# A change to a kernel

A Trainium2 kernel in raw Bass. Each change is traced through the code before it is run; then its result is given, and at the end why.

## The inputs

The reference program's inputs, by name, type and shape:

~~~text
x: float32 [32, 32, 256]
itok_B_1_198: int32 [32]
itok_B_0_7: int32 [32]
L0_cond_weights: float32 [200, 32, 32]
L0_ffn_ln1_w: float32 [256]
L0_ffn_ln2_w: float32 [256]
L0_ffn_wq: float32 [256, 2048]
L0_ffn_wk: float32 [256, 512]
L0_ffn_wv: float32 [256, 512]
L0_ffn_wo: float32 [2048, 256]
L0_ffn_gate_w: float32 [32, 256]
L0_ffn_bias_e: float32 [32]
L0_ffn_weg: float32 [32, 256, 128]
L0_ffn_weu: float32 [32, 256, 128]
L0_ffn_wed: float32 [32, 128, 256]
L0_ffn_wsg: float32 [256, 128]
L0_ffn_wsu: float32 [256, 128]
L0_ffn_wsd: float32 [128, 256]
L1_cond_weights: float32 [8, 32, 32]
L1_ffn_U: float32 [8, 256, 64]
L1_ffn_V: float32 [8, 64, 256]
L1_ffn_W1: float32 [256, 256]
L1_ffn_b1: float32 [256]
L1_ffn_W2: float32 [256, 8]
L1_ffn_b2: float32 [8]
~~~

## The kernel

This version passes the check below. Parts that the changes do not touch are left out, as marked.

~~~python
import numpy as np
import concourse.bass as bass
from concourse import mybir
from contextlib import ExitStack
B, S, H = 32, 32, 256
TOK = B * S
P = 128
NT = TOK // P
BT = P // S
HC = H // P
HQ, HKV, D = 16, 4, 128
GQ = HQ // HKV
NPAIR = HKV // 2
FR = D // 2
NC = 2
CT = NT // NC
CW = TOK // NC
E, K, I = 32, 4, 128
NSUB = 8
R = 64
KR = NSUB * R
MOE_TILES = TOK * K // P + E
EPS = 1e-6
NORM_MIN = 1e-12
THETA = 10000.0
SM_SCALE = float(1.0 / np.sqrt(np.float32(D)))
MASKED = float(-1e9 * np.sqrt(D))
RSQRT_SEED = 1597463007.0
C_IDENT = 0
C_COS = C_IDENT + P
C_SIN = C_COS + S
C_MASK = C_SIN + 2 * S
C_TRI = C_MASK + S
C_IOTA = C_TRI + P
C_ROW0 = C_IOTA + E
C_PART = C_ROW0 + E
C_PMOD = C_PART + 1
C_TOK = C_PMOD + 1
C_END = C_TOK + NT
# ... lines 40 to 56 left out
def build(nc, x, cond0, cond1, w_cond0, w_cond1, consts, ln1, ln2, wq, wk, wv, wo, gate, bias_e,
          weg, weu, wed, wsg, wsu, wsd, u_t, v_t, w1, b1, w2, b2, out):
    F32, BF16, I32, U32 = mybir.dt.float32, mybir.dt.bfloat16, mybir.dt.int32, mybir.dt.uint32
    ALU, ACT, AX = mybir.AluOpType, mybir.ActivationFunctionType, mybir.AxisListType.X
    ctx = ExitStack()
    with ctx:
        def sb(name, shape, dt=F32):
            return ctx.enter_context(nc.sbuf_tensor(name, shape, dt))
        def sem(name):
            return ctx.enter_context(nc.semaphore(name))
        cst = sb("cst", [P, C_END])
        h_sb = sb("h_sb", [P, NT, H])
        xs = sb("xs", [P, NT, H])
        xT = sb("xT", [P, HC, TOK])
        cond_sb = sb("cond_sb", [P, 2, NT], I32)
        cidx = sb("cidx", [P, 2, NT], I32)
        wbd = sb("wbd", [P, 2, NT, P])
        ln1_sb = sb("ln1_sb", [P, HC])
        ln2_sb = sb("ln2_sb", [P, H])
        ss = sb("ss", [P, NT])
        rs = sb("rs", [P, 3, CT])
# ... lines 78 to 92 left out
        rank = sb("rank", [P, NT, E])
# ... lines 94 to 112 left out
        arena = sb("arena", [P, sum(sizes.values())])
# ... lines 114 to 127 left out
        v_sb = part("v").rearrange("p (i n) -> p i n", i=CT)
        pr = part("pr").rearrange("p (n i s b k) -> p n i s b k", n=2, i=2, s=2, b=BT)
        prT = part("prT").rearrange("p (n i s q) -> p n i s q", n=2, i=2, s=2)
        oT = part("oT").rearrange("p (h t) -> p h t", h=HQ)
        GU = E * HC * 2 * I
        wgu_sb = arena[:, 0:GU].rearrange("p (e c m n) -> p e c m n", e=E, c=HC, m=2)
        wed_sb = arena[:, GU:GU + E * H].rearrange("p (e n) -> p e n", e=E)
        GU_EARLY = starts["q"] // (HC * 2 * I)
        assert GU + E * H <= starts["pr"]
        st = sb("st", [P, 2, 3, CT * BT])
        XB = 4
        x_first = arena[:, starts["oT"]:starts["oT"] + NT * H].rearrange("p (i t) -> p i t", i=NT)
        wst = arena[:, starts["oT"] + NT * H:starts["oT"] + NT * (H + 2 * S)].rearrange("p (m i s) -> p m i s", m=2, s=S)
        free = [starts["pr"]]
        def late(n):
            free[0] += n
            assert free[0] <= at
            return arena[:, free[0] - n:free[0]]
# ... lines 146 to 160 left out
        x_again = late(NT * H).rearrange("p (i t) -> p i t", i=NT)
# ... lines 162 to 164 left out
        b1_sb = late(HC)
        w2_sb = late(HC * NSUB).rearrange("p (c n) -> p c n", c=HC)
        b2_sb = late(NSUB)
        xd = nc.dram_tensor("normed_tokens", (TOK, H), F32, kind="Internal").ap()
        token_map = nc.dram_tensor("token_map", (E * TOK, 1), I32, kind="Internal").ap()
        yd = nc.dram_tensor("expert_out", (MOE_TILES * P, H), F32, kind="Internal").ap()
        ps = ctx.enter_context(nc.psum_tensor("ps", [P, 8, 512], F32))
        ident = cst[:, C_IDENT:C_COS]
        cosT = cst[:, C_COS:C_SIN]
        sinT = cst[:, C_SIN:C_MASK].rearrange("p (e s) -> p e s", e=2)
        mask = cst[:, C_MASK:C_TRI]
        ld_first = sem("ld_first")
        ld_qkv = sem("ld_qkv")
        ld_wo = sem("ld_wo")
        cidx_ready = sem("cidx_ready")
        wst_loaded = [sem(f"wst_loaded{m}") for m in range(2)]
        wbd_ready = sem("wbd_ready")
        ring_filled = sem("ring_filled")
        act_freed = sem("act_freed")
        dve_freed = sem("dve_freed")
        dve_step = sem("dve_step")
        xs_ready = sem("xs_ready")
        k_zeroed = sem("k_zeroed")
        rope_prod = sem("rope_prod")
        rope_done = sem("rope_done")
# ... lines 190 to 195 left out
        probsT_ready = sem("probsT_ready")
        pv_filled = sem("pv_filled")
        o_copied_act = sem("o_copied_act")
        o_copied_dve = sem("o_copied_dve")
        ld_router = sem("ld_router")
        ld_moe = sem("ld_moe")
        ld_again = sem("ld_again")
        ld_l1 = sem("ld_l1")
        x2s_ready = sem("x2s_ready")
        squares_done = sem("squares_done")
        logits_shifted = sem("logits_shifted")
        logits_exp = sem("logits_exp")
# ... lines 208 to 215 left out
        tok_ready = sem("tok_ready")
# ... lines 217 to 247 left out
        final_ready = sem("final_ready")
        stored = sem("stored")
        units = [(c, g) for c in range(NC) for g in range(NPAIR)]
        DVE_JOBS = ("k", "q", "wo", "logits", "shared_gu", "rank", "table", "shared_y")
        jobs = [("cond", c) for c in range(NC)] + [("xT", c) for c in range(NC)]
        def qk_jobs(c, g):
            return [("k", c, g)] + [("q", c, g, j) for j in range(GQ)]
        def v_jobs(c):
            return [("v", c, n) for n in range(CT // 2)]
        jobs += qk_jobs(0, 0) + v_jobs(0) + qk_jobs(0, 1) + qk_jobs(1, 0) + v_jobs(1)
        jobs += [("wo", 0)] + qk_jobs(1, 1) + [("x2T", 0), ("logits", 0), ("shared_gu", 0), ("wo", 1)]
        jobs += [("rank", 0), ("shared_y", 0), ("x2T", 1), ("logits", 1), ("shared_gu", 1), ("rank", 1)]
        jobs += [("table", 0), ("shared_y", 1)]
        place = {job: n for n, job in enumerate(jobs)}
        freed_by = {}
        count = {"act": 0, "dve": 0}
        for job in jobs:
# ... lines 265 to 267 left out
        def slot(job):
            n = place[job] % 2
            return ps[:, 2 * n:2 * n + 2, :]
        def wait_filled(eng, job):
            eng.wait_ge(ring_filled, place[job] + 1)
        ropes = [job for job in jobs if job[0] in ("k", "q")]
        rope_no = {job: n for n, job in enumerate(ropes)}
        N_FIRST = 3 + 2 * BT
        def o_dst(g, n, b):
            heads = oT[:, 2 * g * GQ:2 * (g + 1) * GQ, :]
            return heads.rearrange("p j (n i b q) -> p n b i j q", n=2, b=BT, q=S)[:, n, b]
        def o_src(b):
            return ps[:, 4 + b, :].rearrange("p (i j q) -> p i j q", i=2, q=S)
        block = ctx.enter_context(nc.Block())
        @block.sync
        def _(sp):
            sp.dma_start(cst[:], consts).then_inc(ld_first, 16)
            for m, cond in enumerate((cond0, cond1)):
                for q in range(BT):
                    sp.dma_start(cond_sb[S * q:S * q + S, m, :],
                                 cond[q:q + 1, :].broadcast_to([S, NT])).then_inc(ld_first, 16)
            sp.dma_start(x_first, x.rearrange("(i b) c t -> (b c) i t", b=BT)).then_inc(ld_first, 16)
            sp.dma_start(ln1_sb[:], ln1).then_inc(ld_first, 16)
            sp.dma_start(wk_sb[:], wk).then_inc(ld_qkv, 16)
            sp.dma_start(wq_sb[:], wq).then_inc(ld_qkv, 16)
            sp.dma_start(wv_sb[:], wv).then_inc(ld_qkv, 16)
            sp.dma_start(wo_sb[:], wo).then_inc(ld_wo, 16)
            for dst, src in ((gate_sb[:], gate), (bias_sb[:], bias_e.broadcast_to([P, E])),
# ... lines 296 to 325 left out
            for i in range(NT):
                sp.wait_ge(final_ready, i + 1)
                sp.dma_start(o_t[i], h_sb[:, i, :]).then_inc(stored, 16)
            sp.wait_ge(stored, 16 * NT)
        @block.gpsimd
        def _(pool):
            pool.wait_ge(cidx_ready, 1)
            for m, w in enumerate((w_cond0, w_cond1)):
                for i in range(NT):
                    pool.indirect_dma_start(out=wst[:, m, i, :], out_offset=None, in_=w,
                                            in_offset=bass.IndirectOffsetOnAxis(ap=cidx[:, m, i:i + 1], axis=0)
                                            ).then_inc(wst_loaded[m], 16)
            pool.wait_ge(k_zeroed, 1)
            for n, job in enumerate(ropes):
                kind, c, g = job[:3]
# ... lines 341 to 384 left out
                                            ).then_inc(picked_up[i % 2], 16)
        @block.scalar
        def _(act):
            for c in range(NC):
                wait_filled(act, ("cond", c))
                y = slot(("cond", c)).rearrange("p b (i t) -> p (b i) t", t=H)
                for i in range(CT):
                    nc.scalar.activation(xs[:, c * CT + i, :], y[:, i, :], ACT.Square,
                                         accum_out=ss[:, c * CT + i:c * CT + i + 1])
                nc.scalar.activation(h_sb[:, c * CT:(c + 1) * CT, :], y, ACT.Copy).then_inc(act_freed, 1)
            for c in range(NC):
                wait_filled(act, ("xT", c))
                if c == 0:
                    act.wait_ge(ld_first, 16 * N_FIRST)
                for hc in range(HC):
                    last = nc.scalar.activation(xT[:, hc, c * CW:(c + 1) * CW], slot(("xT", c))[:, hc, :], ACT.Copy,
                                                scale=ln1_sb[:, hc:hc + 1])
                last.then_inc(act_freed, 1)
            def copy_v(c):
                for n in range(CT // 2):
                    wait_filled(act, ("v", c, n))
                    nc.scalar.activation(v_sb[:, 2 * n:2 * n + 2, :], slot(("v", c, n)), ACT.Copy).then_inc(act_freed, 1)
            def exps(u):
                for s in range(2):
                    act.wait_ge(shifted, 2 * u + s + 1)
                    nc.scalar.activation(pr[:, s], pr[:, s], ACT.Exp, scale=SM_SCALE).then_inc(exp_done, 1)
            def copy_probsT(u):
                for s in range(2):
                    act.wait_ge(probsT_filled, 2 * u + s + 1)
                    nc.scalar.activation(prT[:, s], ps[:, 6 + s, :].rearrange("p (i k t) -> p i k t", i=2, k=2),
                                         ACT.Copy).then_inc(probsT_ready, 1)
            def copy_o(u):
                c, g = units[u]
                for n in range(2):
                    act.wait_ge(pv_filled, 2 * u + n + 1)
                    for b in range(2):
                        last = nc.scalar.activation(o_dst(g, n, b), o_src(b), ACT.Copy)
                    last.then_inc(o_copied_act, 1)
            copy_v(0)
            exps(0)
            copy_probsT(0)
            copy_o(0)
# ... lines 427 to 436 left out
            def router(c):
                wait_filled(act, ("x2T", c))
                nc.scalar.activation(xT[:, :, c * CW:(c + 1) * CW], slot(("x2T", c)), ACT.Copy).then_inc(act_freed, 1)
                act.wait_ge(logits_shifted, c + 1)
                p = probs[:, c * CT:(c + 1) * CT, :]
                nc.scalar.activation(p, p, ACT.Exp).then_inc(logits_exp, 1)
                wait_filled(act, ("shared_gu", c))
                if c:
                    act.wait_ge(ring_filled, place["shared_y", c - 1] + 1)
                nc.scalar.activation(sh[:], slot(("shared_gu", c))[:, 0, :], ACT.Tanh, scale=0.5).then_inc(shared_tanh, 1)
# ... lines 447 to 514 left out
        def _(dve):
            step = [0]
            def link(ins):
                step[0] += 1
                ins.then_inc(dve_step, 1)
                dve.wait_ge(dve_step, step[0])
            def rsqrt_mean(c, v, y, t):
                link(nc.vector.tensor_scalar(v, ss[:, c * CT:(c + 1) * CT], 1.0 / H, EPS, ALU.mult, ALU.add))
                link(nc.vector.tensor_scalar(y.bitcast(I32), v.bitcast(I32), -0.5, RSQRT_SEED, ALU.mult, ALU.add))
                for _ in range(3):
                    link(nc.vector.scalar_tensor_tensor(out=t, in0=y, scalar=-0.5, in1=y, op0=ALU.mult, op1=ALU.mult))
                    link(nc.vector.tensor_tensor(t, t, v, ALU.mult))
                    link(nc.vector.scalar_tensor_tensor(out=y, in0=t, scalar=1.5, in1=y, op0=ALU.add, op1=ALU.mult))
            nc.vector.memset(wbd[:], 0.0)
            nc.vector.memset(k_sb[:], 0.0).then_inc(k_zeroed, 1)
            dve.wait_ge(ld_first, 16 * N_FIRST)
            nc.vector.tensor_scalar(cidx[:], cond_sb[:], float(S), cst[:, C_PMOD:C_PMOD + 1],
                                    ALU.mult, ALU.add).then_inc(cidx_ready, 1)
            for m in range(2):
                dve.wait_ge(wst_loaded[m], 16 * NT)
                for q in range(BT):
                    last = nc.vector.tensor_copy(wbd[S * q:S * q + S, m, :, S * q:S * q + S], wst[S * q:S * q + S, m])
                last.then_inc(wbd_ready, 1)
                if m == 0:
                    for c in range(NC):
                        dve.wait_ge(act_freed, freed_by["cond", c][1])
                        v, y, t = rs[:, 0], rs[:, 1], rs[:, 2]
                        rsqrt_mean(c, v, y, t)
                        for i in range(CT):
                            n = c * CT + i
                            last = nc.vector.tensor_scalar(xs[:, n, :], h_sb[:, n, :], y[:, i:i + 1], None, ALU.mult)
                        last.then_inc(xs_ready, 1)
            def rope(job):
                n = rope_no[job]
                wait_filled(dve, job)
# ... lines 550 to 577 left out
            def copy_o(u):
                c, g = units[u]
                for n in range(2):
                    dve.wait_ge(pv_filled, 2 * u + n + 1)
                    for b in range(2, BT):
                        last = nc.vector.tensor_copy(o_dst(g, n, b), o_src(b))
                    last.then_inc(o_copied_dve, 1)
            def residual(c):
                wait_filled(dve, ("wo", c))
                hc = h_sb[:, c * CT:(c + 1) * CT, :]
                y = slot(("wo", c)).rearrange("p b (i t) -> p (b i) t", t=H)
                nc.vector.tensor_tensor(hc, y, hc, ALU.add).then_inc(dve_freed, 1)
            def second_norm(c):
                dve.wait_ge(squares_done, c + 1)
                if c == 0:
                    dve.wait_ge(ld_router, 16 * 6)
                v, y, t = rs[:, 0], rs[:, 1], rs[:, 2]
                rsqrt_mean(c, v, y, t)
                for i in range(CT):
                    n = c * CT + i
                    last = nc.vector.scalar_tensor_tensor(out=xs[:, n, :], in0=h_sb[:, n, :], scalar=y[:, i:i + 1],
                                                          in1=ln2_sb[:], op0=ALU.mult, op1=ALU.mult)
                last.then_inc(x2s_ready, 1)
# ... lines 601 to 609 left out
            def router_choose(c):
                tiles = slice(c * CT, (c + 1) * CT)
                p = probs[:, tiles, :]
                dve.wait_ge(logits_exp, c + 1)
                link(nc.vector.tensor_reduce(rt[:, 1], p, AX, ALU.add))
                link(nc.vector.reciprocal(rt[:, 2], rt[:, 1]))
                link(nc.vector.tensor_tensor(p, p, rt[:, 2, :, None].broadcast_to([P, CT, E]), ALU.mult))
                link(nc.vector.tensor_tensor(biased[:, tiles, :], p, bias_sb[:, None, :].broadcast_to([P, CT, E]), ALU.add))
                for i in range(c * CT, (c + 1) * CT):
                    last = nc.vector.max(top[:, i, :], biased[:, i, :])
                link(last)
                for i in range(c * CT, (c + 1) * CT):
                    last = nc.vector.max_index(top_at[:, i, :], top[:, i, :], biased[:, i, :])
                link(last)
                link(nc.vector.tensor_copy(top_f[:, tiles, :], top_at[:, tiles, 0:K]))
                flags = picked[:, tiles].rearrange("p i k e -> p (i k) e")
                link(nc.vector.tensor_tensor(flags, cst[:, None, C_IOTA:C_ROW0].broadcast_to([P, CT * K, E]),
                                             top_f[:, tiles, :].rearrange("p i k -> p (i k)")[:, :, None].broadcast_to([P, CT * K, E]),
                                             ALU.is_equal))
                with nc.allow_low_precision(reason="sums of flags are 0 or 1"):
                    nc.vector.tensor_reduce(chosen[:, tiles, :], picked[:, tiles].rearrange("p i k e -> p i e k"),
                                            AX, ALU.add).then_inc(chosen_ready, 1)
                link(nc.vector.tensor_tensor(tmp_ke[:], picked[:, tiles], p[:, :, None, :].broadcast_to([P, CT, K, E]), ALU.mult))
                link(nc.vector.tensor_reduce(w4[:, tiles, :], tmp_ke[:], AX, ALU.add))
                link(nc.vector.tensor_reduce(rw[:, 0, tiles], w4[:, tiles, :], AX, ALU.add))
                link(nc.vector.tensor_scalar(rw[:, 0, tiles], rw[:, 0, tiles], NORM_MIN, None, ALU.max))
                link(nc.vector.reciprocal(rw[:, 1, tiles], rw[:, 0, tiles]))
                link(nc.vector.tensor_scalar(rw[:, 1, tiles], rw[:, 1, tiles], 0.5, None, ALU.mult))
                link(nc.vector.tensor_tensor(w4[:, tiles, :], w4[:, tiles, :],
                                             rw[:, 1, tiles, None].broadcast_to([P, CT, K]), ALU.mult))
            def shared_hidden(c):
                dve.wait_ge(shared_tanh, c + 1)
                y = slot(("shared_gu", c))
                link(nc.vector.scalar_tensor_tensor(out=sh[:], in0=sh[:], scalar=1.0, in1=y[:, 0, :], op0=ALU.add, op1=ALU.mult))
                nc.vector.scalar_tensor_tensor(out=sh[:], in0=sh[:], scalar=0.5, in1=y[:, 1, :],
                                               op0=ALU.mult, op1=ALU.mult).then_inc(dve_freed, 1)
            def rows(c):
                tiles = slice(c * CT, (c + 1) * CT)
                wait_filled(dve, ("rank", c))
                y = slot(("rank", c))[:, 0, 0:CT * E].rearrange("p (i e) -> p i e", e=E)
                link(nc.vector.tensor_copy(rank[:, tiles, :], y))
                link(nc.vector.tensor_tensor(row_of[:, tiles, :], rank[:, tiles, :],
                                             cst[:, None, C_ROW0:C_PART].broadcast_to([P, CT, E]), ALU.add))
                link(nc.vector.tensor_tensor(tmp_ke[:], picked[:, tiles], row_of[:, tiles, None, :].broadcast_to([P, CT, K, E]), ALU.mult))
                link(nc.vector.tensor_reduce(row_f[:, tiles, :], tmp_ke[:], AX, ALU.add))
                nc.vector.tensor_copy(row_i[:, tiles, :], row_f[:, tiles, :]).then_inc(rows_ready, 1)
                if c == 0:
                    dve.sem_inc(dve_freed, 1)
            def tile_tables():
                n_e, c_e, cum, first, done, t = (tab[:, m] for m in range(6))
                link(nc.vector.tensor_copy(n_e, slot(("rank", 1))[:, 1, 0:E]))
# ... lines 661 to 684 left out
                M = MOE_TILES
# ... lines 686 to 693 left out
            def shared_add(c):
                wait_filled(dve, ("shared_y", c))
                hc = h_sb[:, c * CT:(c + 1) * CT, :]
                ins = nc.vector.tensor_tensor(hc, slot(("shared_y", c)).rearrange("p b (i t) -> p (b i) t", t=H), hc, ALU.add)
                ins.then_inc(dve_freed, 1)
                dve.wait_ge(dve_freed, freed_by["shared_y", c][1])
                if c == 0:
                    dve.wait_ge(ld_again, 16)
                link(nc.vector.tensor_tensor(hc, hc, x_again[:, c * CT:(c + 1) * CT, :], ALU.add))
            nc.vector.memset(ones[:], 1.0)
            nc.vector.memset(zeros_i[:], 0).then_inc(zeros_ready, 1)
            nc.vector.tensor_copy(tok_i[:], cst[:, C_TOK:C_END]).then_inc(tok_ready, 1)
            nc.vector.tensor_copy(tri[:], cst[:, C_TRI:C_IOTA]).then_inc(tri_ready, 1)
            for job in qk_jobs(0, 0):
# ... lines 708 to 731 left out
            softmax_norm(3)
            shared_hidden(0)
            router_choose(0)
            copy_o(3)
            residual(1)
            second_norm(1)
            rows(0)
            shared_add(0)
            router_shift(1)
            router_choose(1)
            shared_hidden(1)
            rows(1)
            tile_tables()
            shared_add(1)
            def hidden(n, k, first):
                dve.wait_ge(tanh_done, n + 1)
                g, u = ps[:, 2 + k % 2, 0:I], ps[:, 2 + k % 2, I:2 * I]
                nc.vector.scalar_tensor_tensor(out=ga[:, k % 2], in0=th[:, k % 2], scalar=1.0, in1=g,
# ... lines 750 to 808 left out
        def _(pe):
            def claim(job):
                n = place[job]
                if n >= 2:
                    pe.wait_ge(*freed_by[jobs[n - 2]])
            pe.wait_ge(wbd_ready, 1)
            pe.wait_ge(ld_first, 16 * N_FIRST)
            for c in range(NC):
                claim(("cond", c))
                y = slot(("cond", c)).rearrange("p b (i t) -> p (b i) t", t=H)
                for i in range(CT):
                    last = nc.tensor.matmul(y[:, i, :], wbd[:, 0, c * CT + i, :], x_first[:, c * CT + i, :], start=True, stop=True)
                last.then_inc(ring_filled, 1)
            for c in range(NC):
                claim(("xT", c))
                pe.wait_ge(xs_ready, c + 1)
                for i in range(CT):
                    for hc in range(HC):
                        last = nc.tensor.transpose(slot(("xT", c))[:, hc, i * P:(i + 1) * P],
                                                   xs[:, c * CT + i, hc * P:(hc + 1) * P], ident)
                last.then_inc(ring_filled, 1)
            def project_qk(c, g):
                pe.wait_ge(act_freed, freed_by["xT", c][1])
                for job in qk_jobs(c, g):
                    claim(job)
                    for e in range(2):
                        for hc in range(HC):
                            w = wk_sb[:, hc, g, e, :] if job[0] == "k" else wq_sb[:, hc, g, job[3], e, :]
                            last = nc.tensor.matmul(slot(job)[:, e, :], w, xT[:, hc, c * CW:(c + 1) * CW],
                                                    start=(hc == 0), stop=(hc == HC - 1))
                    last.then_inc(ring_filled, 1)
            def project_v(c):
                for job in v_jobs(c):
                    claim(job)
                    for n in range(2):
                        i = c * CT + 2 * job[2] + n
                        for hc in range(HC):
                            last = nc.tensor.matmul(slot(job)[:, n, :], xT[:, hc, i * P:(i + 1) * P], wv_sb[:, hc, :],
                                                    start=(hc == 0), stop=(hc == HC - 1))
                    last.then_inc(ring_filled, 1)
            def scores(u):
                pe.wait_ge(rope_done, (u + 1) * (GQ + 1))
                if u:
                    pe.wait_ge(o_copied_act, 2 * u)
                for n in range(2):
                    bank = ps[:, 4 + n, :].rearrange("p (i s b k) -> p i b s k", i=2, s=2, b=BT)
                    for i in range(2):
                        for b in range(BT):
                            blk = (2 * n + i) * BT + b
                            for e in range(2):
                                last = nc.tensor.matmul(bank[:, i, b], q_sb[:, u % 2, e, blk].rearrange("p j q -> p (j q)"),
                                                        k_sb[:, u % 2, e, blk].rearrange("p s k -> p (s k)"),
                                                        start=(e == 0), stop=(e == 1))
                    last.then_inc(scores_filled, 1)
            def attend(u):
                c, g = units[u]
                for n in range(2):
                    pe.wait_ge(probs_ready, 2 * u + n + 1)
                    if u and n == 0:
                        pe.wait_ge(o_copied_dve, 2 * u)
                    for i in range(2):
                        for s in range(2):
                            last = nc.tensor.transpose(ps[:, 6 + n, (2 * i + s) * P:(2 * i + s + 1) * P],
                                                       pr[:, n, i, s].rearrange("p b k -> p (b k)"), ident)
                    last.then_inc(probsT_filled, 1)
                for n in range(2):
                    if n == 0:
                        pe.wait_ge(probsT_ready, 2 * u + 2)
                        pe.wait_ge(act_freed, freed_by["v", c, CT // 2 - 1][1])
                    else:
                        pe.wait_ge(o_copied_act, 2 * u + 1)
                        pe.wait_ge(o_copied_dve, 2 * u + 1)
                    for i in range(2):
                        for s in range(2):
                            kv = 2 * g + s
                            for b in range(BT):
                                rows = slice(S * b, S * b + S)
                                last = nc.tensor.matmul(ps[:, 4 + b, (2 * i + s) * P:(2 * i + s + 1) * P],
                                                        v_sb[rows, 2 * n + i, kv * D:(kv + 1) * D],
                                                        prT[rows, n, i, s, :], start=True, stop=True)
                    last.then_inc(pv_filled, 1)
            def project_o(c):
                claim(("wo", c))
                pe.wait_ge(o_copied_act, 4 * (c + 1))
                pe.wait_ge(o_copied_dve, 4 * (c + 1))
                if c == 0:
                    pe.wait_ge(ld_wo, 16)
                y = slot(("wo", c)).rearrange("p b (i t) -> p (b i) t", t=H)
                for i in range(CT):
                    for h in range(HQ):
                        last = nc.tensor.matmul(y[:, i, :], oT[:, h, i * P:(i + 1) * P], wo_sb[:, h, :],
                                                start=(h == 0), stop=(h == HQ - 1))
                last.then_inc(ring_filled, 1)
            pe.wait_ge(ld_qkv, 48)
            project_qk(0, 0)
            project_v(0)
            scores(0)
            project_qk(0, 1)
            attend(0)
            scores(1)
            project_qk(1, 0)
            project_v(1)
            attend(1)
            scores(2)
            project_o(0)
            project_qk(1, 1)
            attend(2)
            scores(3)
            def transpose_second(c):
                claim(("x2T", c))
                pe.wait_ge(x2s_ready, c + 1)
                for i in range(CT):
                    for hc in range(HC):
                        last = nc.tensor.transpose(slot(("x2T", c))[:, hc, i * P:(i + 1) * P],
                                                   xs[:, c * CT + i, hc * P:(hc + 1) * P], ident)
                last.then_inc(ring_filled, 1)
            def router(c):
                pe.wait_ge(act_freed, freed_by["x2T", c][1])
                if c == 0:
                    pe.wait_ge(ld_router, 16 * 6)
                claim(("logits", c))
                for i in range(CT):
                    n = c * CT + i
                    for hc in range(HC):
                        last = nc.tensor.matmul(slot(("logits", c))[:, 0, i * E:(i + 1) * E], xT[:, hc, n * P:(n + 1) * P],
                                                gate_sb[:, hc, :], start=(hc == 0), stop=(hc == HC - 1))
                last.then_inc(ring_filled, 1)
                claim(("shared_gu", c))
                for m, w in enumerate((wsg_sb, wsu_sb)):
                    for hc in range(HC):
                        last = nc.tensor.matmul(slot(("shared_gu", c))[:, m, :], w[:, hc, :], xT[:, hc, c * CW:(c + 1) * CW],
                                                start=(hc == 0), stop=(hc == HC - 1))
                last.then_inc(ring_filled, 1)
            def ranks(c):
                claim(("rank", c))
                pe.wait_ge(chosen_ready, c + 1)
                if c == 0:
                    pe.wait_ge(tri_ready, 1)
                for i in range(CT):
                    n = c * CT + i
                    y = slot(("rank", c))[:, 0, i * E:(i + 1) * E]
                    last = nc.tensor.matmul(y, tri[:], chosen[:, n, :], start=True, stop=(n == 0))
                    for m in range(n):
                        last = nc.tensor.matmul(y, ones[:], chosen[:, m, :], start=False, stop=(m == n - 1))
                if c == NC - 1:
                    for m in range(NT):
                        last = nc.tensor.matmul(slot(("rank", c))[:, 1, 0:E], ones[:], chosen[:, m, :],
                                                start=(m == 0), stop=(m == NT - 1))
                last.then_inc(ring_filled, 1)
            def shared_out(c):
                claim(("shared_y", c))
                pe.wait_ge(*freed_by["shared_gu", c])
                y = slot(("shared_y", c)).rearrange("p b (i t) -> p (b i) t", t=H)
                for i in range(CT):
                    last = nc.tensor.matmul(y[:, i, :], sh[:, i * P:(i + 1) * P], wsd_sb[:], start=True, stop=True)
                last.then_inc(ring_filled, 1)
            transpose_second(0)
            router(0)
            attend(3)
            project_o(1)
            ranks(0)
            shared_out(0)
            transpose_second(1)
            router(1)
            ranks(1)
            claim(("table", 0))
            pe.wait_ge(tile_tok_ready, 1)
            M = MOE_TILES
            nc.tensor.transpose(slot(("table", 0))[:, 0, 0:M], tile_tok[0:M], ident[0:M, 0:M])
            nc.tensor.transpose(slot(("table", 0))[0:1, 0, M:2 * M], col[0:M, 1:2], ident[0:M, 0:M]).then_inc(ring_filled, 1)
# ... lines 979 to 1008 left out
            def down(n, k, first):
                pe.wait_ge(h_copied, n + 1)
                if not first:
                    pe.wait_ge(y_copied, n - 1)
                w = wed_sb[:, expert(k), :].rearrange("p e n -> p (e n)")
                nc.tensor.matmul(ps[:, 6 + k % 2, 0:H], hmT[:, k % 2], w, start=True, stop=True).then_inc(y_filled, 1)
# ... lines 1015 to 1052 left out
            down(n - 1, 2, False)
            down(n, 3, False)
            pe.wait_ge(ld_l1, 16 * 6)
            pe.wait_ge(y_copied, MOE_TILES)
            def transpose_vx(i):
                pe.wait_ge(vx_ready, i + 1)
                for m in range(KR // P):
# ... lines 1060 to 1104 left out
def layout(a):
    def g(name):
        return np.asarray(a[name])
    def feat(w, n):
        return w.reshape(HC, P, n).transpose(1, 0, 2)
    wq = g("L0_ffn_wq").reshape(HC, P, NPAIR, 2, GQ, FR, 2).transpose(1, 0, 2, 4, 6, 3, 5)
    wk = g("L0_ffn_wk").reshape(HC, P, NPAIR, 2, FR, 2).transpose(1, 0, 2, 5, 3, 4)
    return {
        "x": g("x"), "cond0": g("itok_B_1_198").reshape(NT, BT).T, "cond1": g("itok_B_0_7").reshape(NT, BT).T,
        "w_cond0": g("L0_cond_weights").reshape(-1, S), "w_cond1": g("L1_cond_weights").reshape(-1, S),
        "consts": constants(),
        "ln1": g("L0_ffn_ln1_w").reshape(HC, P).T, "ln2": g("L0_ffn_ln2_w").reshape(1, H),
        "wq": wq.reshape(P, HC, NPAIR, GQ, 2, P), "wk": wk.reshape(P, HC, NPAIR, 2, P),
# ... lines 1118 to 1129 left out
def kernel(**inputs):
# ... lines 1131 to 1134 left out
    args = {name: nc.dram_tensor(name, v.shape, mybir.dt.from_np(v.dtype), kind="ExternalInput").ap()
            for name, v in arrays.items()}
    args["out"] = nc.dram_tensor("out", (B, S, H), mybir.dt.float32, kind="ExternalOutput").ap()
# ... lines 1138 to 1141 left out
~~~

## The check

Each version is built for the chip and then run in the instruction-level simulator with its race detector on. The run must end, and the outputs must be finite and agree with the reference within bounds. A version can fail by a data race, a semaphore race, a deadlock, NaN or inf, wrong values, a read of memory that it has not written, or a refusal by the build. The simulator fills memory that was never written with NaN and refuses most reads of bytes that still belong to an earlier tile.

## Change 1, to the kernel above

~~~diff
--- before.py
+++ after.py
@@ -68,8 +68,7 @@
         h_sb = sb("h_sb", [P, NT, H])
         xs = sb("xs", [P, NT, H])
         xT = sb("xT", [P, HC, TOK])
-        cond_sb = sb("cond_sb", [P, 2, NT], I32)
-        cidx = sb("cidx", [P, 2, NT], I32)
+        subj = sb("subj", [B, 2], I32)
         wbd = sb("wbd", [P, 2, NT, P])
         ln1_sb = sb("ln1_sb", [P, HC])
         ln2_sb = sb("ln2_sb", [P, H])
@@ -137,7 +136,7 @@
         st = sb("st", [P, 2, 3, CT * BT])
         XB = 4
         x_first = arena[:, starts["oT"]:starts["oT"] + NT * H].rearrange("p (i t) -> p i t", i=NT)
-        wst = arena[:, starts["oT"] + NT * H:starts["oT"] + NT * (H + 2 * S)].rearrange("p (m i s) -> p m i s", m=2, s=S)
+        mix = arena[0:B, starts["oT"] + NT * H:starts["oT"] + NT * H + 2 * S * S].rearrange("b (m n) -> b m n", m=2)
         free = [starts["pr"]]
         def late(n):
             free[0] += n
@@ -165,6 +164,7 @@
         b1_sb = late(HC)
         w2_sb = late(HC * NSUB).rearrange("p (c n) -> p c n", c=HC)
         b2_sb = late(NSUB)
+        mixd = nc.dram_tensor("mixing", (2, B, S * S), F32, kind="Internal").ap()
         xd = nc.dram_tensor("normed_tokens", (TOK, H), F32, kind="Internal").ap()
         token_map = nc.dram_tensor("token_map", (E * TOK, 1), I32, kind="Internal").ap()
         yd = nc.dram_tensor("expert_out", (MOE_TILES * P, H), F32, kind="Internal").ap()
@@ -173,17 +173,19 @@
         cosT = cst[:, C_COS:C_SIN]
         sinT = cst[:, C_SIN:C_MASK].rearrange("p (e s) -> p e s", e=2)
         mask = cst[:, C_MASK:C_TRI]
+        ld_subj = sem("ld_subj")
         ld_first = sem("ld_first")
+        ld_x = sem("ld_x")
         ld_qkv = sem("ld_qkv")
         ld_wo = sem("ld_wo")
-        cidx_ready = sem("cidx_ready")
-        wst_loaded = [sem(f"wst_loaded{m}") for m in range(2)]
-        wbd_ready = sem("wbd_ready")
+        mix_stored = [sem(f"mix_stored{m}") for m in range(2)]
+        mix_gathered = [sem(f"mix_gathered{m}") for m in range(2)]
+        wbd_zeroed = sem("wbd_zeroed")
+        wbd_ready = [sem(f"wbd_ready{m}") for m in range(2)]
         ring_filled = sem("ring_filled")
         act_freed = sem("act_freed")
         dve_freed = sem("dve_freed")
         dve_step = sem("dve_step")
-        xs_ready = sem("xs_ready")
         k_zeroed = sem("k_zeroed")
         rope_prod = sem("rope_prod")
         rope_done = sem("rope_done")
@@ -201,6 +203,7 @@
         ld_moe = sem("ld_moe")
         ld_again = sem("ld_again")
         ld_l1 = sem("ld_l1")
+        x1s_ready = sem("x1s_ready")
         x2s_ready = sem("x2s_ready")
         squares_done = sem("squares_done")
         logits_shifted = sem("logits_shifted")
@@ -248,16 +251,15 @@
         final_ready = sem("final_ready")
         stored = sem("stored")
         units = [(c, g) for c in range(NC) for g in range(NPAIR)]
-        DVE_JOBS = ("k", "q", "wo", "logits", "shared_gu", "rank", "table", "shared_y")
-        jobs = [("cond", c) for c in range(NC)] + [("xT", c) for c in range(NC)]
+        DVE_JOBS = ("cond", "k", "q", "wo", "logits", "shared_gu", "rank", "table", "shared_y")
+        jobs = [("cond", 0), ("cond", 1), ("xT", 0)]
         def qk_jobs(c, g):
             return [("k", c, g)] + [("q", c, g, j) for j in range(GQ)]
         def v_jobs(c):
             return [("v", c, n) for n in range(CT // 2)]
-        jobs += qk_jobs(0, 0) + v_jobs(0) + qk_jobs(0, 1) + qk_jobs(1, 0) + v_jobs(1)
-        jobs += [("wo", 0)] + qk_jobs(1, 1) + [("x2T", 0), ("logits", 0), ("shared_gu", 0), ("wo", 1)]
-        jobs += [("rank", 0), ("shared_y", 0), ("x2T", 1), ("logits", 1), ("shared_gu", 1), ("rank", 1)]
-        jobs += [("table", 0), ("shared_y", 1)]
+        jobs += qk_jobs(0, 0) + [("xT", 1)] + v_jobs(0) + qk_jobs(0, 1) + qk_jobs(1, 0) + v_jobs(1)
+        jobs += [("wo", 0)] + qk_jobs(1, 1) + [("x2T", 0), ("logits", 0), ("shared_gu", 0), ("rank", 0), ("shared_y", 0)]
+        jobs += [("wo", 1), ("x2T", 1), ("logits", 1), ("shared_gu", 1), ("rank", 1), ("table", 0), ("shared_y", 1)]
         place = {job: n for n, job in enumerate(jobs)}
         freed_by = {}
         count = {"act": 0, "dve": 0}
@@ -272,7 +274,6 @@
             eng.wait_ge(ring_filled, place[job] + 1)
         ropes = [job for job in jobs if job[0] in ("k", "q")]
         rope_no = {job: n for n, job in enumerate(ropes)}
-        N_FIRST = 3 + 2 * BT
         def o_dst(g, n, b):
             heads = oT[:, 2 * g * GQ:2 * (g + 1) * GQ, :]
             return heads.rearrange("p j (n i b q) -> p n b i j q", n=2, b=BT, q=S)[:, n, b]
@@ -281,12 +282,10 @@
         block = ctx.enter_context(nc.Block())
         @block.sync
         def _(sp):
+            sp.dma_start(subj[:, 0:1], cond0).then_inc(ld_subj, 16)
+            sp.dma_start(subj[:, 1:2], cond1).then_inc(ld_subj, 16)
+            sp.dma_start(x_first, x.rearrange("(i b) c t -> (b c) i t", b=BT)).then_inc(ld_x, 16)
             sp.dma_start(cst[:], consts).then_inc(ld_first, 16)
-            for m, cond in enumerate((cond0, cond1)):
-                for q in range(BT):
-                    sp.dma_start(cond_sb[S * q:S * q + S, m, :],
-                                 cond[q:q + 1, :].broadcast_to([S, NT])).then_inc(ld_first, 16)
-            sp.dma_start(x_first, x.rearrange("(i b) c t -> (b c) i t", b=BT)).then_inc(ld_first, 16)
             sp.dma_start(ln1_sb[:], ln1).then_inc(ld_first, 16)
             sp.dma_start(wk_sb[:], wk).then_inc(ld_qkv, 16)
             sp.dma_start(wq_sb[:], wq).then_inc(ld_qkv, 16)
@@ -329,12 +328,11 @@
             sp.wait_ge(stored, 16 * NT)
         @block.gpsimd
         def _(pool):
-            pool.wait_ge(cidx_ready, 1)
+            pool.wait_ge(ld_subj, 32)
             for m, w in enumerate((w_cond0, w_cond1)):
-                for i in range(NT):
-                    pool.indirect_dma_start(out=wst[:, m, i, :], out_offset=None, in_=w,
-                                            in_offset=bass.IndirectOffsetOnAxis(ap=cidx[:, m, i:i + 1], axis=0)
-                                            ).then_inc(wst_loaded[m], 16)
+                pool.indirect_dma_start(out=mix[:, m, :], out_offset=None, in_=w,
+                                        in_offset=bass.IndirectOffsetOnAxis(ap=subj[:, m:m + 1], axis=0)
+                                        ).then_inc(mix_gathered[m], 16)
             pool.wait_ge(k_zeroed, 1)
             for n, job in enumerate(ropes):
                 kind, c, g = job[:3]
@@ -385,17 +383,24 @@
                                             ).then_inc(picked_up[i % 2], 16)
         @block.scalar
         def _(act):
+            act.wait_ge(wbd_zeroed, 1)
+            for m in range(2):
+                act.wait_ge(mix_gathered[m], 16)
+                act.dma_start(mixd[m], mix[:, m, :]).then_inc(mix_stored[m], 16)
+                act.wait_ge(mix_stored[m], 16)
+                rows = mixd[m].rearrange("(i q) (c d) -> q c i d", q=BT, c=S)
+                for q in range(BT):
+                    act.dma_start(wbd[S * q:S * q + S, m, :, S * q:S * q + S], rows[q]).then_inc(wbd_ready[m], 16)
             for c in range(NC):
-                wait_filled(act, ("cond", c))
-                y = slot(("cond", c)).rearrange("p b (i t) -> p (b i) t", t=H)
+                act.wait_ge(*freed_by["cond", c])
                 for i in range(CT):
-                    nc.scalar.activation(xs[:, c * CT + i, :], y[:, i, :], ACT.Square,
-                                         accum_out=ss[:, c * CT + i:c * CT + i + 1])
-                nc.scalar.activation(h_sb[:, c * CT:(c + 1) * CT, :], y, ACT.Copy).then_inc(act_freed, 1)
-            for c in range(NC):
+                    last = nc.scalar.activation(xs[:, c * CT + i, :], h_sb[:, c * CT + i, :], ACT.Square,
+                                                accum_out=ss[:, c * CT + i:c * CT + i + 1])
+                last.then_inc(squares_done, 1)
+            def copy_xT(c):
                 wait_filled(act, ("xT", c))
                 if c == 0:
-                    act.wait_ge(ld_first, 16 * N_FIRST)
+                    act.wait_ge(ld_first, 32)
                 for hc in range(HC):
                     last = nc.scalar.activation(xT[:, hc, c * CW:(c + 1) * CW], slot(("xT", c))[:, hc, :], ACT.Copy,
                                                 scale=ln1_sb[:, hc:hc + 1])
@@ -420,6 +425,8 @@
                     for b in range(2):
                         last = nc.scalar.activation(o_dst(g, n, b), o_src(b), ACT.Copy)
                     last.then_inc(o_copied_act, 1)
+            copy_xT(0)
+            copy_xT(1)
             copy_v(0)
             exps(0)
             copy_probsT(0)
@@ -525,25 +532,19 @@
                     link(nc.vector.scalar_tensor_tensor(out=t, in0=y, scalar=-0.5, in1=y, op0=ALU.mult, op1=ALU.mult))
                     link(nc.vector.tensor_tensor(t, t, v, ALU.mult))
                     link(nc.vector.scalar_tensor_tensor(out=y, in0=t, scalar=1.5, in1=y, op0=ALU.add, op1=ALU.mult))
-            nc.vector.memset(wbd[:], 0.0)
+            nc.vector.memset(wbd[:], 0.0).then_inc(wbd_zeroed, 1)
             nc.vector.memset(k_sb[:], 0.0).then_inc(k_zeroed, 1)
-            dve.wait_ge(ld_first, 16 * N_FIRST)
-            nc.vector.tensor_scalar(cidx[:], cond_sb[:], float(S), cst[:, C_PMOD:C_PMOD + 1],
-                                    ALU.mult, ALU.add).then_inc(cidx_ready, 1)
-            for m in range(2):
-                dve.wait_ge(wst_loaded[m], 16 * NT)
-                for q in range(BT):
-                    last = nc.vector.tensor_copy(wbd[S * q:S * q + S, m, :, S * q:S * q + S], wst[S * q:S * q + S, m])
-                last.then_inc(wbd_ready, 1)
-                if m == 0:
-                    for c in range(NC):
-                        dve.wait_ge(act_freed, freed_by["cond", c][1])
-                        v, y, t = rs[:, 0], rs[:, 1], rs[:, 2]
-                        rsqrt_mean(c, v, y, t)
-                        for i in range(CT):
-                            n = c * CT + i
-                            last = nc.vector.tensor_scalar(xs[:, n, :], h_sb[:, n, :], y[:, i:i + 1], None, ALU.mult)
-                        last.then_inc(xs_ready, 1)
+            for c in range(NC):
+                wait_filled(dve, ("cond", c))
+                nc.vector.tensor_copy(h_sb[:, c * CT:(c + 1) * CT, :], slot(("cond", c)).rearrange("p b (i t) -> p (b i) t", t=H)
+                                      ).then_inc(dve_freed, 1)
+                v, y, t = rs[:, 0], rs[:, 1], rs[:, 2]
+                dve.wait_ge(squares_done, c + 1)
+                rsqrt_mean(c, v, y, t)
+                for i in range(CT):
+                    n = c * CT + i
+                    last = nc.vector.tensor_scalar(xs[:, n, :], h_sb[:, n, :], y[:, i:i + 1], None, ALU.mult)
+                last.then_inc(x1s_ready, 1)
             def rope(job):
                 n = rope_no[job]
                 wait_filled(dve, job)
@@ -588,7 +589,7 @@
                 y = slot(("wo", c)).rearrange("p b (i t) -> p (b i) t", t=H)
                 nc.vector.tensor_tensor(hc, y, hc, ALU.add).then_inc(dve_freed, 1)
             def second_norm(c):
-                dve.wait_ge(squares_done, c + 1)
+                dve.wait_ge(squares_done, NC + c + 1)
                 if c == 0:
                     dve.wait_ge(ld_router, 16 * 6)
                 v, y, t = rs[:, 0], rs[:, 1], rs[:, 2]
@@ -696,10 +697,7 @@
                 hc = h_sb[:, c * CT:(c + 1) * CT, :]
                 ins = nc.vector.tensor_tensor(hc, slot(("shared_y", c)).rearrange("p b (i t) -> p (b i) t", t=H), hc, ALU.add)
                 ins.then_inc(dve_freed, 1)
-                dve.wait_ge(dve_freed, freed_by["shared_y", c][1])
-                if c == 0:
-                    dve.wait_ge(ld_again, 16)
-                link(nc.vector.tensor_tensor(hc, hc, x_again[:, c * CT:(c + 1) * CT, :], ALU.add))
+            dve.wait_ge(ld_first, 32)
             nc.vector.memset(ones[:], 1.0)
             nc.vector.memset(zeros_i[:], 0).then_inc(zeros_ready, 1)
             nc.vector.tensor_copy(tok_i[:], cst[:, C_TOK:C_END]).then_inc(tok_ready, 1)
@@ -732,17 +730,20 @@
             softmax_norm(3)
             shared_hidden(0)
             router_choose(0)
+            rows(0)
             copy_o(3)
+            shared_add(0)
             residual(1)
             second_norm(1)
-            rows(0)
-            shared_add(0)
             router_shift(1)
             router_choose(1)
             shared_hidden(1)
             rows(1)
             tile_tables()
             shared_add(1)
+            dve.wait_ge(dve_freed, freed_by["shared_y", 1][1])
+            dve.wait_ge(ld_again, 16)
+            link(nc.vector.tensor_tensor(h_sb[:], h_sb[:], x_again, ALU.add))
             def hidden(n, k, first):
                 dve.wait_ge(tanh_done, n + 1)
                 g, u = ps[:, 2 + k % 2, 0:I], ps[:, 2 + k % 2, I:2 * I]
@@ -811,25 +812,29 @@
                 n = place[job]
                 if n >= 2:
                     pe.wait_ge(*freed_by[jobs[n - 2]])
-            pe.wait_ge(wbd_ready, 1)
-            pe.wait_ge(ld_first, 16 * N_FIRST)
+            pe.wait_ge(wbd_ready[0], 16 * BT)
+            pe.wait_ge(ld_x, 16)
             for c in range(NC):
                 claim(("cond", c))
                 y = slot(("cond", c)).rearrange("p b (i t) -> p (b i) t", t=H)
                 for i in range(CT):
                     last = nc.tensor.matmul(y[:, i, :], wbd[:, 0, c * CT + i, :], x_first[:, c * CT + i, :], start=True, stop=True)
                 last.then_inc(ring_filled, 1)
-            for c in range(NC):
+            def transpose_first(c):
                 claim(("xT", c))
-                pe.wait_ge(xs_ready, c + 1)
+                if c == 0:
+                    pe.wait_ge(ld_first, 32)
+                pe.wait_ge(x1s_ready, c + 1)
                 for i in range(CT):
                     for hc in range(HC):
                         last = nc.tensor.transpose(slot(("xT", c))[:, hc, i * P:(i + 1) * P],
                                                    xs[:, c * CT + i, hc * P:(hc + 1) * P], ident)
                 last.then_inc(ring_filled, 1)
-            def project_qk(c, g):
+            def project_qk(c, g, before=None):
                 pe.wait_ge(act_freed, freed_by["xT", c][1])
-                for job in qk_jobs(c, g):
+                for n, job in enumerate(qk_jobs(c, g)):
+                    if n == GQ and before is not None:
+                        transpose_probs(before)
                     claim(job)
                     for e in range(2):
                         for hc in range(HC):
@@ -837,6 +842,9 @@
                             last = nc.tensor.matmul(slot(job)[:, e, :], w, xT[:, hc, c * CW:(c + 1) * CW],
                                                     start=(hc == 0), stop=(hc == HC - 1))
                     last.then_inc(ring_filled, 1)
+                if before is not None:
+                    attend(before, 0)
+                    attend(before, 1)
             def project_v(c):
                 for job in v_jobs(c):
                     claim(job)
@@ -860,8 +868,7 @@
                                                         k_sb[:, u % 2, e, blk].rearrange("p s k -> p (s k)"),
                                                         start=(e == 0), stop=(e == 1))
                     last.then_inc(scores_filled, 1)
-            def attend(u):
-                c, g = units[u]
+            def transpose_probs(u):
                 for n in range(2):
                     pe.wait_ge(probs_ready, 2 * u + n + 1)
                     if u and n == 0:
@@ -871,22 +878,23 @@
                             last = nc.tensor.transpose(ps[:, 6 + n, (2 * i + s) * P:(2 * i + s + 1) * P],
                                                        pr[:, n, i, s].rearrange("p b k -> p (b k)"), ident)
                     last.then_inc(probsT_filled, 1)
-                for n in range(2):
-                    if n == 0:
-                        pe.wait_ge(probsT_ready, 2 * u + 2)
-                        pe.wait_ge(act_freed, freed_by["v", c, CT // 2 - 1][1])
-                    else:
-                        pe.wait_ge(o_copied_act, 2 * u + 1)
-                        pe.wait_ge(o_copied_dve, 2 * u + 1)
-                    for i in range(2):
-                        for s in range(2):
-                            kv = 2 * g + s
-                            for b in range(BT):
-                                rows = slice(S * b, S * b + S)
-                                last = nc.tensor.matmul(ps[:, 4 + b, (2 * i + s) * P:(2 * i + s + 1) * P],
-                                                        v_sb[rows, 2 * n + i, kv * D:(kv + 1) * D],
-                                                        prT[rows, n, i, s, :], start=True, stop=True)
-                    last.then_inc(pv_filled, 1)
+            def attend(u, n):
+                c, g = units[u]
+                if n == 0:
+                    pe.wait_ge(probsT_ready, 2 * u + 2)
+                    pe.wait_ge(act_freed, freed_by["v", c, CT // 2 - 1][1])
+                else:
+                    pe.wait_ge(o_copied_act, 2 * u + 1)
+                    pe.wait_ge(o_copied_dve, 2 * u + 1)
+                for i in range(2):
+                    for s in range(2):
+                        kv = 2 * g + s
+                        for b in range(BT):
+                            rows = slice(S * b, S * b + S)
+                            last = nc.tensor.matmul(ps[:, 4 + b, (2 * i + s) * P:(2 * i + s + 1) * P],
+                                                    v_sb[rows, 2 * n + i, kv * D:(kv + 1) * D],
+                                                    prT[rows, n, i, s, :], start=True, stop=True)
+                last.then_inc(pv_filled, 1)
             def project_o(c):
                 claim(("wo", c))
                 pe.wait_ge(o_copied_act, 4 * (c + 1))
@@ -899,21 +907,6 @@
                         last = nc.tensor.matmul(y[:, i, :], oT[:, h, i * P:(i + 1) * P], wo_sb[:, h, :],
                                                 start=(h == 0), stop=(h == HQ - 1))
                 last.then_inc(ring_filled, 1)
-            pe.wait_ge(ld_qkv, 48)
-            project_qk(0, 0)
-            project_v(0)
-            scores(0)
-            project_qk(0, 1)
-            attend(0)
-            scores(1)
-            project_qk(1, 0)
-            project_v(1)
-            attend(1)
-            scores(2)
-            project_o(0)
-            project_qk(1, 1)
-            attend(2)
-            scores(3)
             def transpose_second(c):
                 claim(("x2T", c))
                 pe.wait_ge(x2s_ready, c + 1)
@@ -962,12 +955,28 @@
                 for i in range(CT):
                     last = nc.tensor.matmul(y[:, i, :], sh[:, i * P:(i + 1) * P], wsd_sb[:], start=True, stop=True)
                 last.then_inc(ring_filled, 1)
+            transpose_first(0)
+            pe.wait_ge(ld_qkv, 48)
+            project_qk(0, 0)
+            transpose_first(1)
+            project_v(0)
+            scores(0)
+            project_qk(0, 1, before=0)
+            scores(1)
+            project_qk(1, 0, before=1)
+            project_v(1)
+            scores(2)
+            project_o(0)
+            project_qk(1, 1, before=2)
+            scores(3)
             transpose_second(0)
             router(0)
-            attend(3)
+            transpose_probs(3)
+            ranks(0)
+            attend(3, 0)
+            shared_out(0)
+            attend(3, 1)
             project_o(1)
-            ranks(0)
-            shared_out(0)
             transpose_second(1)
             router(1)
             ranks(1)
@@ -1053,6 +1062,7 @@
             down(n - 1, 2, False)
             down(n, 3, False)
             pe.wait_ge(ld_l1, 16 * 6)
+            pe.wait_ge(wbd_ready[1], 16 * BT)
             pe.wait_ge(y_copied, MOE_TILES)
             def transpose_vx(i):
                 pe.wait_ge(vx_ready, i + 1)
@@ -1110,8 +1120,8 @@
     wq = g("L0_ffn_wq").reshape(HC, P, NPAIR, 2, GQ, FR, 2).transpose(1, 0, 2, 4, 6, 3, 5)
     wk = g("L0_ffn_wk").reshape(HC, P, NPAIR, 2, FR, 2).transpose(1, 0, 2, 5, 3, 4)
     return {
-        "x": g("x"), "cond0": g("itok_B_1_198").reshape(NT, BT).T, "cond1": g("itok_B_0_7").reshape(NT, BT).T,
-        "w_cond0": g("L0_cond_weights").reshape(-1, S), "w_cond1": g("L1_cond_weights").reshape(-1, S),
+        "x": g("x"), "cond0": g("itok_B_1_198").reshape(B, 1), "cond1": g("itok_B_0_7").reshape(B, 1),
+        "w_cond0": g("L0_cond_weights").reshape(-1, S * S), "w_cond1": g("L1_cond_weights").reshape(-1, S * S),
         "consts": constants(),
         "ln1": g("L0_ffn_ln1_w").reshape(HC, P).T, "ln2": g("L0_ffn_ln2_w").reshape(1, H),
         "wq": wq.reshape(P, HC, NPAIR, GQ, 2, P), "wk": wk.reshape(P, HC, NPAIR, 2, P),
~~~

### Trace

1. The hunks in order.
 - Buffers: `cond_sb`, `cidx` go; `subj` [32,2] comes; `wst` becomes `mix` on partitions 0-31 of the arena; DRAM `mixd` (2,32,1024) is new.
 - Semaphores: `ld_subj`, `ld_x`, `mix_stored[m]`, `mix_gathered[m]`, `wbd_zeroed`, `wbd_ready[m]`, `x1s_ready` come; `cidx_ready`, `wst_loaded`, `xs_ready` go.
 - Ring: "cond" joins `DVE_JOBS`; ("xT",1) moves behind q(0,0); ("wo",1) moves behind ("shared_y",0).
 - SP: `ld_first` covers `cst` and `ln1_sb` only; x is on `ld_x`.
 - Pool: two gathers of 1024-element rows.
 - ACT: stores `mix`, loads `wbd` blocks, squares from `h_sb`, `copy_xT`.
 - DVE: copies cond out of PSUM; `second_norm` waits `NC + c + 1`; tail reordered; one `x_again` add.
 - PE: `transpose_first`, `transpose_probs`, `attend(u, n)`, new schedule, `wbd_ready[1]` wait.
 - Layout: `cond` [32,1], weights by whole subject rows.

2. Does the new indexing build the same `wbd`? Formerly partition S*q+c, column i held weight row cond[i*4+q]*32 + c. Now `mix[b]` is subject row cond[b], and `"(i q) (c d) -> q c i d"` gives rows[q][c,i,d] = mixd[4i+q, 32c+d]. Destination `wbd[S*q:S*q+S, m, :, S*q:S*q+S]` is [32, 8, 32], the same shape. For q=0 i=0 it is batch 0; for q=3 i=7 it is batch 31. Partition is dim 0 of the SBUF side. The values agree.

3. Does `mix` fit and stay alone? `oT` is viewed with 16 heads of CW = 512, 8192 elements. `x_first` takes 2048 and `mix` 2048 more, so both end at 4096 inside it. The first writers of `oT` are the two `copy_o(0)`, after `pv_filled`. ACT waits `mix_stored[1]` before its first square, and PE needs `x1s_ready`, hence `squares_done`, before `xT`. The last read of `mix` therefore precedes attention. `x_first` is read by the cond matmuls, whose completion DVE waits for at `wait_filled(dve, ("cond", c))`. No overlap in time.

4. Are the DMA chains ordered? The gather waits `ld_subj` 32 = two loads of 16. ACT waits `mix_gathered[m]` 16, stores, waits `mix_stored[m]` 16, then reads `mixd[m]`. The Trainium skill's DMA page says queue order does not order a dependent DMA, and the full completion count does; that count is awaited here. The four block loads need the zeros: `act.wait_ge(wbd_zeroed, 1)` stands first. PE waits 16*BT = 64 = 4*16 on `wbd_ready[0]`, and on `wbd_ready[1]` before the second layer. Each semaphore's wait equals its whole sum, so no partial mix can meet it.

5. The cond stage, c=0. PE fills banks 0-1, ring 1. DVE copies to `h_sb[:, 0:4]` and raises `dve_freed` to 1. ACT waits `freed_by["cond", 0]`, squares into `xs` and `ss`, raises `squares_done` to 1. DVE waits 1, computes `rs`, scales into `xs[:, 0:4]`, `x1s_ready` 1. The write of `xs` by DVE follows the square's scratch write through `squares_done`. DVE's read of its own `h_sb` copy is covered by ACT's wait on `dve_freed`, then `squares_done`. For c=1 the counts are 2, 2, 2. `second_norm` then expects 3 and 4, which fits one increment per hidden `squares`; the body of `squares` is not printed.

6. Reuse of `rs` for c=1: could `y` be overwritten while c=0's last scaling reads it? Before writing `y`, `link` waits on completion of the `v` write, which was issued later than the scaling on a strict FIFO engine, and `squares_done` 2 lies between. It closes.

7. Who covers `cst` and `ln1_sb` now? PE waits `ld_first` 32 before the first transpose with `ident`; ACT waits 32 before `ln1_sb`; DVE waits 32 before `tok_i` and `tri`. Pool lost its implied wait, but any rope work follows ring fills beyond PE's wait. Waits of 32 equal the two increments.

8. Ring places: cond0 0, cond1 1, xT0 2, k 3, q 4-7, xT1 8, v 9-10, unit (0,1) 11-15, unit (1,0) 16-20, v 21-22, wo0 23, unit (1,1) 24-28, x2T0 29, logits0 30, gu0 31, rank0 32, shared_y0 33, wo1 34, x2T1 35, logits1 36, gu1 37, rank1 38, table 39, shared_y1 40. PE's calls follow exactly this order. ACT frees xT0, xT1, v, x2T in list order. DVE's printed tail frees shared_gu0, rank0, shared_y0, wo1, then the c=1 jobs. The counts from `freed_by` therefore name the right instructions.

9. Does the tail deadlock? `ranks(0)` claims on logits0 (30) and needs `chosen_ready` 1, raised before `rows(0)`. `rows(0)` then needs only rank0. `attend(3, 0)` gives `pv_filled` 7; `shared_out(0)` claims on gu0, freed by `shared_hidden(0)`; `attend(3, 1)` waits copies 7 of ACT and DVE. wo1 claims on rank0, freed in `rows(0)`. x2T1 claims on shared_y0, freed by `shared_add(0)`, which stands before `residual(1)`. No cycle. `transpose_probs(3)` waits `probs_ready` 7 and 8 from `softmax_norm(3)`, which is ahead of all this.

10. Does `transpose_probs(before)` ahead of the last q job make a cycle? For before=0 it stands at n = 4, needing `probs_ready` 1 and 2. PE has by then filled k and three q jobs. If DVE placed the rope of the fourth q ahead of `softmax_norm(0)`, both would block. That DVE order lies in the lines left out, and the printed code does not decide it. The `attend` halves stay after all five jobs, as before, so `copy_o` gains no new cycle.

11. PSUM banks: `transpose_probs` writes banks 6 and 7. For u=0 nobody used them; for u=3 it waits `o_copied_dve` 6, the copies of b=2,3. `attend(u, 0)` overwrites 4 and 5 after `probsT_ready`, which follows the softmax's read of the scores. Ring slots stay in banks 0-3. No collision.

12. Removed waits in `shared_add`: chunk 0's add is followed by `residual(1)`, which touches tiles 4-7, so bytes are disjoint. The full add waits `freed_by["shared_y", 1]` and `ld_again` 16, then is linked. Every earlier `h_sb` add has increments within that count. The load of `x_again` sits in left-out SP lines.

13. Weighing. Riskiest new access: the ACT block loads into `wbd` from `mixd`, closed by `wbd_zeroed`, `mix_stored[m]` and the 64-count wait on PE. The one open place is step 10, resting on unseen DVE order; no printed line shows a fault. The forecast is that the version passes, with deadlock as the remaining risk.

Verdict before the run: it passes the check (chance of passing: 80 in 100).

### Result

The version passed the check.

## Why change 1 passed

A near version failed with a data race:

~~~text
RaceCondition: Single-core race (core 0)
READ(cst) without proper synchronization with prior op WRITE(cst) that updates ld_first to 16, but this READ only waited on ld_first >= 0. The prior op is SDMA packets on HWDGE queue of SP (qSPDynamicHW) engines 0,1,2,3,4,5,6,7,8,9,10,11,12,13,14,15 (#3 on engine 0).
Prior Instruction I-55 :  SP DMACopy out=[dt.float32@cst_set:[[458, 128], [1, 458]]] in=[dt.float32@consts_set:[[458, 128], [1, 458]]] queue=qSPDynamicHW mode=Copy oob_is_err=True cce_op=AluOpType.bypass single_packet=False ant_dge_precooked=True  update:S[ld_first]+=16
[cut]
~~~

From that version to this one:

~~~diff
--- before.py
+++ after.py
@@ -698,4 +698,5 @@
                 ins = nc.vector.tensor_tensor(hc, slot(("shared_y", c)).rearrange("p b (i t) -> p (b i) t", t=H), hc, ALU.add)
                 ins.then_inc(dve_freed, 1)
+            dve.wait_ge(ld_first, 32)
             nc.vector.memset(ones[:], 1.0)
             nc.vector.memset(zeros_i[:], 0).then_inc(zeros_ready, 1)
@@ -1062,4 +1063,5 @@
             down(n, 3, False)
             pe.wait_ge(ld_l1, 16 * 6)
+            pe.wait_ge(wbd_ready[1], 16 * BT)
             pe.wait_ge(y_copied, MOE_TILES)
             def transpose_vx(i):
~~~

The delicate place is DVE's first printed read of the constants. The change removes `dve.wait_ge(ld_first, 16 * N_FIRST)`, which stood ahead of the `cidx` computation and covered every later DVE read of `cst`. The new norm loop waits on `ring_filled` for ("cond", c) and on `squares_done`. PE fills those jobs after only `wbd_ready[0]` and `ld_x`, and ACT reaches `squares_done` without waiting on `ld_first`. So neither implies that `cst` has landed; the PE and ACT waits on `ld_first` come later, for `ident` and `ln1_sb`.

The added `dve.wait_ge(ld_first, 32)` restores the order before `nc.vector.tensor_copy(tok_i[:], cst[:, C_TOK:C_END])` and the copy to `tri`. SP adds 16 for `cst` and 16 for `ln1_sb`, so 32 is the full sum and means both loads landed.

The near version lacks that line (and PE's wait on `wbd_ready[1]`, which has no part in this message), and its run reports a `READ(cst)` that "only waited on ld_first >= 0" against the load I-55. The message is cut before the reader; the `tok_i` copy is likely. The deciding rule, that a DMA's data has landed once its full completion count has arrived and that a smaller count does not show it, is the Trainium skill's (DMA: Bandwidth & Descriptors), and the message shows the checker reporting a read that had waited for none of that count. The near version was not run on a chip.

The trace in hindsight. Step 7 decided it: it listed who now waits for `cst` and quoted DVE's wait of 32 before `tok_i` and `tri`, one of the two lines the near version lacks. Recounted: 2 x 16 = 32 on `ld_first`, 4 x 16 = 64 on `wbd_ready[m]`, ring places 0 to 40, `squares_done` 3 and 4 for the second norm. Steps 5 (`squares`), 7 (Pool's rope work), 8 (`copy_v(1)` on ACT, `shared_out(1)` on PE), 10 (DVE's order around the fourth q rope), 11 (softmax reads) and 12 (the `x_again` load) rest on left-out lines. The pass settles step 10's doubt: no deadlock in the simulated run. Step 13 named the `wbd` block loads as riskiest; they are closed, but the near version broke at the constants.

To carry over. When a change removes an engine's early wait on a load, or splits that load's semaphore, list every later read by that engine of the loaded buffers and check that each still follows a wait for the full count, directly or through another engine that had waited.
